# A change to a kernel

A Trainium2 kernel in raw Bass. Each change is traced through the code before it is run; then its result is given, and at the end why.

## The kernel

This version passes the check below. Parts that the changes do not touch are left out, as marked.

~~~python
from contextlib import ExitStack
import numpy as np
import concourse.bass as bass
from concourse import mybir
F32 = mybir.dt.float32
F32R = mybir.dt.float32r
I32 = mybir.dt.int32
U8 = mybir.dt.uint8
BF16 = mybir.dt.bfloat16
ALU = mybir.AluOpType
ACT = mybir.ActivationFunctionType
AX = mybir.AxisListType.X
P = 128
NB = 8
S = 512
NT = 4
D = 256
H = 16
DH = 64
NN = NB * NT
# ... lines 21 to 26 left out
E8, M = 8, 128
NS_E = 2 * NN + E8
CAP = NN * P
F = 512
NS_H = NN + E8 - 1
ROW = D + 2
class Dry:
# ... lines 34 to 38 left out
    def value_load(self, *a, **k):
        return 0
class Counts:
    def __init__(self, nc, ctx):
        self.nc, self.ctx = nc, ctx
        self.sem, self.value, self.real = {}, {}, False
        self.idle, self.over, self.count, self.landed = {True: [], False: []}, set(), {}, []
# ... lines 46 to 55 left out
    def did(self, name, *key):
        step = 16 if name[:2] in ("d_", "i_") else 1
        if not self.real:
            if name not in self.sem:
                self.begin(name)
            assert name not in self.over, name
            i = self.sem[name][0]
            self.count[i] += step
            assert key not in self.value[name], (name, key)
            self.value[name][key] = self.count[i]
        return self.sem[name][1], step
    def mark(self):
        self.landed.append([(name, *list(v)[-1]) for name, v in self.value.items() if name[:2] in ("d_", "i_")])
    def retire(self, last, kept=()):
        for name in list(self.sem):
            if name not in self.over and self.born[name] <= last and not name.startswith(kept):
                self.over.add(name)
                self.idle[name[:2] == "i_"].append(self.sem[name])
# ... lines 74 to 76 left out
    def wait_ge(self, *conds):
        if not self.c.real:
            return
        want = {}
        flat = list(conds)
        while flat:
            x = flat.pop(0)
            if isinstance(x, list):
                flat = x + flat
            elif x is not None:
                i, sem = self.c.sem[x[0]]
                v = self.c.value[x[0]][x[1:]]
                if v > max(self.seen.get(i, 0), want.get(i, (0, 0))[0]):
                    want[i] = (v, sem)
        for i, (v, sem) in want.items():
            self.e.wait_ge(sem, v)
            self.seen[i] = v
class Cell:
    def __init__(self, ap, *over):
        self.ap, self.over = ap, list(over)
class Use:
    def __init__(self, i, cell):
        self.i, self.ap, self.room = i, cell.ap, cell.over
class Ring:
    def __init__(self, cells):
        self.cells = [c if isinstance(c, Cell) else Cell(c) for c in cells]
        self.n, self.taken = 0, {}
    def take(self, key, *over):
        if key not in self.taken:
            i = self.n % len(self.cells)
            self.n += 1
            self.taken[key] = Use(i, self.cells[i])
            self.cells[i].over = list(over)
        return self.taken[key]
    def of(self, key):
        return self.taken[key] if key in self.taken else Use(0, self.cells[0])
# ... lines 113 to 117 left out
        at = (self.pos + 31) // 32 * 32
# ... lines 119 to 130 left out
def at(name, *key):
    return (name, *key)
# ... lines 133 to 194 left out
def head_steps(b):
# ... lines 196 to 198 left out
    for i in range(NT + 3):
        parts = []
        if i >= 3:
            parts.append((head_back(b, i - 3), 3))
        if i < NT:
            parts.append((head_front(b, i), 2))
        if 1 <= i <= NT:
            parts.append((head_middle(b, i - 1), 11))
# ... lines 207 to 217 left out
def order_one():
# ... lines 219 to 244 left out
    for m in range(last + 2):
        if m >= half and m - half < CLEARS:
            out.append(("clear", m - half))
        if m == FOLD_AT:
            out.append(("fold_value",))
        if m % half == 1 and m // half + 1 < NB:
            side.append([pre_steps(m // half + 1), 0.18, 0.0])
        if m >= half + 2 and (m - 2) % half == 0:
# ... lines 253 to 255 left out
            side.append(hd)
# ... lines 257 to 265 left out
def setup_one(k, nc, ins):
    k.split = (k.hi - 160000) // 32 * 32
    sb, top = Arena(nc, k.base, k.split), Arena(nc, k.split, k.hi)
# ... lines 269 to 280 left out
    k.bias = top("bias", [P, H, 1280])
# ... lines 282 to 316 left out
    k.ob.cells[0].over = [at("nvwo_mm", 0)]
# ... lines 318 to 321 left out
    for cell in k.prod.cells:
        cell.over = [at("wn1", 0), at("wn1", 1)]
    for step, *key in k.order1 + k.tail1:
        if step in ("hs", "hv"):
# ... lines 326 to 331 left out
    k.rS = Ring([k.ps[:, i, :] for i in (0, 1, 2, 3)])
    k.rM = Ring([k.ps[:, i, :] for i in (4, 7)])
    k.acc = [k.ps[:, i, :] for i in (5, 6)]
# ... lines 335 to 337 left out
def sync_one(k, sp, w):
    ins, did = k.ins, k.c.did
# ... lines 340 to 343 left out
    once("ident", cols(k.ident), ins["c_ident"])
# ... lines 345 to 353 left out
def sync_rest(k, sp):
    ins, did = k.ins, k.c.did
# ... lines 356 to 367 left out
    once("bq", cols(k.bq), row(ins["attn_bq"]))
# ... lines 369 to 373 left out
    once("bout", cols(k.bout), row(ins["attn_bout"]))
def sync_one_steps(k, sp, w, order):
    ins, did = k.ins, k.c.did
# ... lines 377 to 407 left out
def tensor_one(k, pe, w, order):
    did, ident = k.c.did, k.ident
    for step, *key in order:
        if step == "turn_x":
# ... lines 412 to 414 left out
            for t in range(NT):
                w.wait_ge(at("norm_x", b, t))
                i = pe.transpose(m.ap[:, t * P:(t + 1) * P], k.xin[:, t, c * P:(c + 1) * P], ident[:, :])
# ... lines 418 to 465 left out
                          start=False, stop=True, tile_position=(DH * j, 0)).then_inc(*did("S", b, p, t, j))
        elif step == "turn_p":
# ... lines 468 to 473 left out
            for j, (kt, t) in enumerate(LOTS[lot]):
                w.wait_ge(at("exp", b, h // 2, t, h % 2))
                i = pe.transpose(m.ap[:, j * P:(j + 1) * P], pb[:, SEG[t] + kt * P:SEG[t] + (kt + 1) * P], ident[:, :])
            i.then_inc(*did("T", b, h, lot))
        elif step == "turn_r":
# ... lines 479 to 481 left out
            for t in range(NT):
                i = pe.transpose(r.ap[:, t * P:(t + 1) * P], k.rcw.of((b, p)).ap[:, t, :], ident[:, :])
# ... lines 484 to 504 left out
        elif step == "pn_turn":
# ... lines 506 to 509 left out
            for j in range(2):
                i = pe.transpose(m.ap[0:2 * HB, j * P:(j + 1) * P], pn.ap[:, j, :, :].rearrange("p u h -> p (u h)"), ident[:, :])
# ... lines 512 to 522 left out
        elif step == "turn_h":
# ... lines 524 to 526 left out
            for t in range(NT):
                i = pe.transpose(m.ap[:, t * P:(t + 1) * P], k.hn[:, t, c * P:(c + 1) * P], ident[:, :])
# ... lines 529 to 548 left out
        elif step == "turn_o":
# ... lines 550 to 553 left out
            for c in range(2):
                i = pe.transpose(m.ap[:, c * P:(c + 1) * P], o.ap[:, c * P:(c + 1) * P], ident[:, :])
# ... lines 556 to 564 left out
def vector_one(k, dv, w, order):
    did = k.c.did
    rM, rS = k.rM, k.rS
    for step, *key in order:
# ... lines 569 to 607 left out
        elif step == "score":
# ... lines 609 to 614 left out
            for j in range(2):
                h = 2 * p + j
                w.wait_ge(at("S", b, p, t, j))
                dv.tensor_tensor_reduce(pb.ap[:, j, SEG[t]:SEG[t] + n], rS.of(("S", b, p, t, j)).ap[:, 0:n],
                                        k.bias[:, h, CAUSAL[t]:CAUSAL[t + 1]], -1.0, sn.ap[:, t, h:h + 1], ALU.add, ALU.min,
# ... lines 620 to 660 left out
        elif step in ("hs", "hv"):
# ... lines 662 to 694 left out
    did = k.c.did
# ... lines 696 to 731 left out
def load_bias(k, e, g):
    fv = k.ins["fside"].rearrange("h (t p) k -> t p h k", p=P)
    for t in range(NT):
        e.dma_start(k.bias[:, 2 * g:2 * g + 2, CAUSAL[t]:CAUSAL[t + 1]],
                    fv[t][:, 2 * g:2 * g + 2, 0:P * (t + 1)]).then_inc(*k.c.did(f"d_bias{g}", t))
def scalar_one(k, ac, w, order):
    did = k.c.did
    rM, rS = k.rM, k.rS
    for step, *key in order:
# ... lines 741 to 745 left out
        elif step == "norm_x":
            b, n = key[0], k.lnx[0]
            w.wait_ge(at("lnx_nm", b))
            for t in range(NT):
                ac.activation(k.xin[:, t, :], k.xin[:, t, :], ACT.Identity, bias=k.nmr[:, t:t + 1],
# ... lines 751 to 784 left out
        elif step == "soft":
# ... lines 786 to 788 left out
            for j in range(2):
                part = pb.ap[:, j, ALL[t][0]:ALL[t][1]]
                w.wait_ge(at("ttr", b, p, t, j))
                ac.activation(part, part, ACT.Exp, bias=ms[:, 0, j, t:t + 1], scale=-1.0,
# ... lines 793 to 814 left out
        elif step == "lat":
# ... lines 816 to 819 left out
            ac.activation(k.latT[0:DH, :], rM.of(("lat", b)).ap[0:DH, :], ACT.Identity, bias=k.bd[:, :]).then_inc(*did("latT", b))
# ... lines 821 to 838 left out
def gpsimd_one(k, po, w, order):
    did = k.c.did
    for step, *key in order:
        if step == "causal":
            g = key[0]
            w.wait_ge(at(f"d_bias{g}", NT - 1))
            for t in range(NT):
                d = k.bias[:, 2 * g:2 * g + 2, CAUSAL[t] + P * t:CAUSAL[t + 1]]
# ... lines 847 to 862 left out
        elif step in ("hs", "hv"):
# ... lines 864 to 885 left out
def order_tail():
# ... lines 887 to 901 left out
    for n, part in enumerate(two):
        out += part + chain[:1]
        chain = chain[1:]
        if n % 4 != 3:
            out.append(next(share))
# ... lines 907 to 920 left out
def setup_two(k, nc, ins):
    sb, low = Arena(nc, k.split, k.hi), Arena(nc, k.base + 17 * 1024, k.split)
# ... lines 923 to 930 left out
    k.before = sb("ew_before", [P, E8, E8])
# ... lines 932 to 967 left out
    k.bank = [Cell(k.ps[:, i, :]) for i in range(8)]
    k.rR, k.rL, k.rG = Ring([k.bank[0], k.bank[5], k.bank[6]]), Ring(k.bank[2:3]), Ring([k.bank[1], k.bank[3]])
    k.rC = Ring(k.bank[0:1])
    k.rU, k.rD = Ring([k.bank[5], k.bank[6]]), Ring(k.bank[0:1])
# ... lines 972 to 990 left out
def sync_two(k, sp, w, order):
    did, ins = k.c.did, k.ins
    def load(name, i, dst, src):
        sp.dma_start(dst, src).then_inc(*did("d_" + name, i))
    for step, *key in order:
        if step == "e_weights":
            load("router", 0, cols(k.wt), ins["moe_wt"].rearrange("(c p) e -> p c e", p=P))
            load("router", 1, cols(k.wg), ins["moe_wg"])
            load("router", 2, cols(k.cT), ins["condT"][:, 0:NB])
            load("router", 3, cols(k.before), ins["c_before"])
            for b in range(NB - 1):
                w.wait_ge([at(f"d_x1_{t % 2}", b, t) for t in range(NT)])
                load(f"ex1_{b}", 0, k.ex1[:, b * NT:(b + 1) * NT, :], k.x1d[b * NT:(b + 1) * NT].rearrange("t p d -> p t d"))
            load("shared", 0, cols(k.sg), ins["sh_gate"].rearrange("(c p) m -> p c m", p=P))
            load("shared", 1, cols(k.su), ins["sh_up"].rearrange("(c p) m -> p c m", p=P))
            load("shared", 2, cols(k.sd), ins["sh_down"].rearrange("(c p) m -> p c m", p=P))
            load("tables", 0, cols(k.upper), ins["c_upper"])
            load("tables", 1, cols(k.thr), ins["c_thr"][:, 0:2 * NN])
            load("tables", 2, cols(k.iota), ins["c_iota"][:, 0:NS_E])
            load("tables", 3, cols(k.place), ins["c_place"])
            load("ec2", 0, cols(k.ec2), row(ins["ln2_b"]))
        elif step == "mha_load":
            w.wait_ge(at("x1", NB - 1, NT - 1))
            load("mw", 0, cols(k.mwqk), ins["wi_qk"].rearrange("(c p) n -> p c n", p=P))
            load("mw", 7, cols(k.mwv), ins["wi_v"].rearrange("(c p) n -> p c n", p=P))
            load("mw", 1, cols(k.mbqk), ins["bi_qk"])
            load("mw", 2, cols(k.mbv), row(ins["bi"][2 * D:3 * D]))
            load("mw", 3, cols(k.mwo), ins["wo2"].rearrange("(c p) n -> p c n", p=P))
            load("mw", 4, cols(k.mbo), row(ins["bo2"]))
            load("mw", 5, cols(k.mg1), row(ins["ln1_g"]))
            load("mw", 6, cols(k.mb1), row(ins["ln1_b"]))
            w.wait_ge(at("d_yd0", 0))
            load("m_x0", 0, cols(k.mx), k.yd[0:NT].rearrange("t p d -> p t d"))
# ... lines 1024 to 1035 left out
        elif step == "keep":
            b = key[0]
            w.wait_ge(at("e_keep", b))
            load("x1c", b, k.x1c[b * NT:(b + 1) * NT].rearrange("t p d -> p t d"), k.ex1[:, b * NT:(b + 1) * NT, :])
# ... lines 1040 to 1045 left out
def tensor_two(k, pe, w, order):
    did, ident = k.c.did, k.ident
    for step, *key in order:
# ... lines 1049 to 1052 left out
        elif step == "r_turn":
            b = key[0]
            for c in range(2):
                m = route_ring(k, b).take(("turn", b, c), at("e_xT", b, c))
                w.wait_ge(at(f"d_ex1_{b}", 0) if b < NB - 1 else at("x1", b, NT - 1), m.room)
                for t in range(NT):
                    i = pe.transpose(m.ap[:, t * P:(t + 1) * P], k.ex1[:, b * NT + t, c * P:(c + 1) * P], ident[:, :])
# ... lines 1060 to 1067 left out
        elif step == "r_back":
# ... lines 1069 to 1075 left out
            for t in range(NT):
                n = b * NT + t - LOT[g][0]
                i = pe.transpose(m.ap[:, n * E8:(n + 1) * E8], l.ap[:, t * P:(t + 1) * P], ident[0:E8, 0:E8])
# ... lines 1079 to 1109 left out
        elif step == "mha_load":
            for i, cell in ((4, k.rM.cells[0]), (7, k.rM.cells[1])):
                k.bank[i].over = list(cell.over)
            k.rR.cells, k.rR.n = [k.bank[0], k.bank[4]], 0
            k.rD.cells, k.rD.n = [k.bank[7], k.bank[2]], 0
        elif step == "expert":
            j = key[0]
            if j < NS_E // 2:
# ... lines 1118 to 1122 left out
                for u in range(2):
                    for c in range(2):
                        i = pe.transpose(m.ap[:, (2 * u + c) * P:(2 * u + c + 1) * P], x.ap[:, u, c * P:(c + 1) * P], ident[:, :])
                i.then_inc(*did("e_sT_t", j))
            if 0 <= j - 1 < NS_E // 2:
                n = j - 1
                w.wait_ge(at("e_te1", 0))
                for u in range(2):
                    k.ereg[n, u] = pe.value_load(k.tei[0:1, 2 * n + u:2 * n + u + 1], min_val=0, max_val=E8 - 1)
                t, m = k.esT.of(n), k.rG.take(("e", n), at("e_ml", n))
                w.wait_ge(at("e_sT", n), at("d_gu", 2 * E8 - 1), m.room)
                for u in range(2):
                    for c in range(2):
                        i = pe.matmul(m.ap[:, u * D:(u + 1) * D], t.ap[:, u, c, :],
                                      k.gu[:, bass.ds(k.ereg[n, u], 1), c * D:(c + 1) * D].rearrange("p o f -> p (o f)"),
                                      start=(c == 0), stop=(c == 1))
                i.then_inc(*did("e_gu", n))
            if 0 <= j - 3 < NS_E // 2:
# ... lines 1141 to 1143 left out
                for u in range(2):
                    i = pe.matmul(m.ap[:, u * D:(u + 1) * D], a.ap[:, u, :],
                                  k.dn[:, bass.ds(k.ereg[n, u], 1), :].rearrange("p o f -> p (o f)"), start=True, stop=True)
                i.then_inc(*did("e_o", n))
            if 0 <= j - 2 < NS_E // 2:
# ... lines 1149 to 1151 left out
                for u in range(2):
                    i = pe.transpose(m.ap[:, u * P:(u + 1) * P], q.ap[:, 0, u, :], ident[:, :])
                i.then_inc(*did("e_aT_t", n))
def vector_two(k, dv, w, order):
    did = k.c.did
    for step, *key in order:
# ... lines 1158 to 1164 left out
        elif step in ("r_soft", "r_rank", "r_cnt", "r_oh"):
            route(k, dv, w, step, key[0])
        elif step == "gate":
# ... lines 1168 to 1170 left out
            col = lambda i: k.esm[:, i, n0:n1]
# ... lines 1172 to 1180 left out
            dv.tensor_tensor(col(3), gates[0], gates[1], ALU.add).then_inc(*did("gate_s", g, 0))
            w.wait_ge(at("gate_s", g, 0))
            dv.tensor_scalar(col(3), col(3), 1e-20, None, ALU.add).then_inc(*did("gate_s", g, 1))
            w.wait_ge(at("gate_s", g, 1))
            dv.reciprocal(col(2), col(3)).then_inc(*did("gate_s", g, 2))
            w.wait_ge(at("gate_s", g, 2))
            for u in range(2):
                dv.tensor_tensor(gates[u], gates[u], col(2), ALU.mult)
# ... lines 1189 to 1224 left out
def count(k, dv, w, g):
    did = k.c.did
# ... lines 1227 to 1239 left out
    inc, exc, row = c[a], c[1 - a], c[2]
# ... lines 1241 to 1255 left out
    dv.tensor_tensor(row[:, :, :], exc[:, :, :], wide8(k.place[:, 0:E8], n), ALU.add).then_inc(*did("c_row", g, 0))
    w.wait_ge(at("c_row", g, 0))
    dv.tensor_tensor(row[:, :, :], row[:, :, :], oh, ALU.mult).then_inc(*did("c_row", g, 1))
    w.wait_ge(at("c_row", g, 1))
    dv.tensor_reduce(k.spos[:, n0:n1, :].rearrange("p t u -> p (t u)"), row[:, :, :], AX, ALU.add).then_inc(*did("c_row", g, 2))
# ... lines 1261 to 1264 left out
    did = k.c.did
# ... lines 1266 to 1299 left out
def places(k, dv, w, g):
    did = k.c.did
    n0, n1 = LOT[g]
    n, row = 2 * (n1 - n0), k.cum[g][2]
    oh = k.oh[:, n0:n1, :, :].rearrange("p t u x -> p (t u) x")
    w.wait_ge(at("s_base", 0))
    dv.tensor_tensor(row[:, :, :], k.exc[g][:, :, :], wide8(k.tot[:, 3, :], n), ALU.add).then_inc(*did("p_row", g, 0))
    w.wait_ge(at("p_row", g, 0))
    dv.tensor_tensor(row[:, :, :], row[:, :, :], oh, ALU.mult).then_inc(*did("p_row", g, 1))
    w.wait_ge(at("p_row", g, 1))
    dv.tensor_reduce(k.spos[:, n0:n1, :].rearrange("p t u -> p (t u)"), row[:, :, :], AX, ALU.add).then_inc(*did("p_row", g, 2))
    w.wait_ge(at("p_row", g, 2))
    dv.tensor_copy(k.epos[:, :].rearrange("p (u t) -> p t u", u=2)[:, n0:n1, :], k.spos[:, n0:n1, :]).then_inc(*did("e_posi", g))
def route(k, dv, w, step, g):
    did = k.c.did
# ... lines 1315 to 1317 left out
    col = lambda i: k.esm[:, i, n0:n1]
    wide = lambda i: k.esm[:, i, n0:n1].unsqueeze(2).broadcast_to([P, GT, E8])
    c0, c1 = k.cmp[:, 0, 0:GT, :, :], k.cmp[:, 1, 0:GT, :, :]
    if step == "r_soft":
        w.wait_ge(at("e_lgc", g))
        dv.tensor_reduce(col(0), lv, AX, ALU.max).then_inc(*did("r_s", g, 0))
        w.wait_ge(at("r_s", g, 0))
        dv.tensor_tensor(lv, lv, wide(0), ALU.subtract).then_inc(*did("r_s", g, 1))
    elif step == "r_rank":
        w.wait_ge(at("r_exp", g))
        dv.tensor_reduce(col(1), lv, AX, ALU.add).then_inc(*did("r_r", g, 0))
        w.wait_ge(at("r_r", g, 0))
        dv.reciprocal(col(2), col(1)).then_inc(*did("r_r", g, 1))
# ... lines 1331 to 1351 left out
def scalar_two(k, ac, w, order):
    did = k.c.did
    for step, *key in order:
# ... lines 1355 to 1362 left out
        elif step == "r_score":
# ... lines 1364 to 1366 left out
            ac.activation(l.ap[:, :], route_ring(k, b).of(("score", b)).ap[0:E8, :], ACT.Identity, bias=k.cs[:, b:b + 1], scale=0.5).then_inc(*did("e_lgT", b))
# ... lines 1368 to 1402 left out
def gpsimd_two(k, po, w, order):
    did = k.c.did
    for step, *key in order:
        if step == "scatter":
            n = key[0]
            w.wait_ge(at("c_pos", lot(n // NT)), at("d_ze", CLEARS - 1), at(f"d_ex1_{n // NT}", 0) if n < NN - NT else at("x1", NB - 1, NT - 1))
            for u in range(2):
                po.indirect_dma_start(k.xed, bass.IndirectOffsetOnAxis(ap=k.sposi[:, n, u:u + 1], axis=0),
                                      k.ex1[:, n, :], None).then_inc(*did("i_sc", n, u))
        elif step == "expert":
            j = key[0]
            def fetch(n):
                x = k.exs.of(n)
                w.wait_ge(at("gix", 0), at("i_sc", NN - 1, 1), x.room)
                for u in range(2):
                    po.indirect_dma_start(x.ap[:, u, :], None, k.xed,
                                          bass.IndirectOffsetOnAxis(ap=k.gix[:, 2 * n + u:2 * n + u + 1], axis=0)).then_inc(*did(f"i_exs{n % 4}", n, u))
# ... lines 1420 to 1445 left out
def period(b):
# ... lines 1447 to 1456 left out
    for s in range(SLOTS):
# ... lines 1458 to 1460 left out
        if 0 <= b < NB and i < SLOTS * NB:
            out[s].append(("m_st", b, g, t, 1 - half))
        elif b == NB - 1 and half == 0:
            out[s] += [("m_st", b, g, t, 1), ("m_st", b, g, t, 0)]
        if 0 <= i < SLOTS * NB:
            out[s].append(("m_max",) + score(i))
        v = n - 3
        if v >= 0 and v % 2 == 0 and v // 32 < NB:
            out[s].append(("m_av", v // 32, v % 32 // 8, v % 8 // 2))
            if v % 8 == 6:
                out[s].append(("m_of", v // 32, v % 32 // 8))
        if s % 8 == 3 and 0 <= n - 11 < 32 * NB:
            out[s].append(("m_back", (n - 11) // 32, (n - 11) % 32 // 8))
        if s % 8 == 4 and 0 <= n + 4 < 32 * NB:
            out[s].append(("m_split", (n + 4) // 32, (n + 4) % 32 // 8))
# ... lines 1476 to 1485 stand in the diff
        out[3].append(("h_load", 0))
        out[17].append(("h_load", 1))
        for i in range(HLOT[0][1] // NT):
            for j, x in enumerate(("h_turn", "h_score", "h_back")):
                out[6 + 3 * i + j].append((x, i))
        out[25].append(("h_gate", 0))
        out[27].append(("h_count", 0))
    if b < 0:
        del out[:FIRST]
    if b == NB:
        del out[4:]
        out[2].append(("h_turn", NB - 2))
        out.append(last_rows(iter([("h_scatter", n) for n in range(*HLOT[0])])))
# ... lines 1499 to 1508 left out
    out += [("f_out", b, 1), ("h_gate", 1), ("f_norm", b, 0)] + some(1)
    out += [("f_out", b, 2), ("f_norm", b, 1)] + some(1) + [("f_out", b, 3), ("f_norm", b, 2), ("f_norm", b, 3)]
    return out + [("h_turn", b), ("h_count", 1)] + list(lots) + [("h_scatter", n) for n in range(*HLOT[1])]
def order_three():
    out = [("m_init",)] + [x for part in fetch_steps(0).values() for x in part]
    out += [("m_fill",), ("p_turn", 0, 0), ("p_turn", 0, 1), ("p_x", 1)]
    out += [("p_qk", 0, 0, 0), ("p_qk", 0, 0, 1), ("p_gather", 1, 0), ("p_qk", 0, 1, 0), ("p_qk", 0, 1, 1), ("p_gather", 1, 1)]
    out += [("p_v", 0, 0), ("p_v", 0, 1), ("m_banks",)] + period(-1)
    for b in range(NB + 1):
        out += period(b)
    out += [("h_score", NB - 1), ("h_back", NB - 1), ("h_gate", HLAST), ("h_count", HLAST)]
    return out + [("h_scatter", n) for n in range(*HLOT[HLAST])] + [("h_slots",)]
# ... lines 1521 to 1528 stand in the diff
    k.myg = Ring([sb(f"m_yg{i}", [P, D]) for i in range(4)])
    at_q = sb.pos
    sb.pos += 4 * S * 4
    ring = [[None] * 6 for _ in range(3)]
    at_cells = {}
    for pair in ((2, 3), (4, 5), (0, 1)):
        if pair == (4, 5):
            sb.pos += 2 * S * 4
        at_cells[pair] = sb.pos
        for cells, name in zip(ring, ("m_qa", "m_qb", "m_kb")):
            for i in pair:
                cells[i] = sb(f"{name}{i}", [P, S], F32R)
    k.qa, k.qb, k.kb = [Ring(cells) for cells in ring]
    at_v = sb.pos
    k.va = Ring([sb(f"m_va{i}", [P, NT, H, 32]) for i in range(2)])
    for i in range(2):
        k.va.cells[i].over = [at("m_va1", i)]
    k.mmx = Ring([sb(f"m_mx{i}", [P, NT, P]) for i in range(2)])
    for i in range(2):
        k.mmx.cells[i].over = [at("m_mx0", i)]
# ... lines 1549 to 1553 left out
    k.of = sb("m_of", [P, S])
# ... lines 1555 to 1560 left out
    k.qM, k.qS = Ring([k.ps[:, 6, :]]), Ring([k.ps[:, 0:2, :], k.ps[:, 2:4, :]])
    k.qE, k.qO = Ring([k.ps[:, 4:6, :]]), Ring([k.ps[:, 7, :]])
    k.qL = Ring(k.qS.cells[1:2])
    k.qP = Ring([k.ps[:, i, :] for i in (4, 5, 6, 7)])
    done = [at("m_exp", NB - 1, G4 - 1, NT - 1, j) for j in range(2)]
    k.qF = Ring([Cell(k.ps[:, 4, :], done), Cell(k.ps[:, 5, :], done), Cell(k.ps[:, 7, :], at("m_of", NB - 1, G4 - 1)), k.qM.cells[0]])
# ... lines 1567 to 1582 left out
def sync_three(k, sp, w, order):
    did, ins = k.c.did, k.ins
    for step, *key in order:
# ... lines 1586 to 1599 left out
            w.wait_ge(at(f"d_kh{kb.i}", b, g, 3))
            for j in range(4):
                sp.dma_start(bits(qa)[high[j], :], bits(qb)[low[j], :]).then_inc(*did(f"d_ql{qa.i}", b, g, j))
        elif step == "p_keep":
            b = key[0]
            w.wait_ge(at("m_ga", b, NT - 1, 1))
            sp.dma_start(k.yd[b * NT:(b + 1) * NT].rearrange("t p d -> p t d"), cols(k.mx)).then_inc(*did("d_myd", b))
        elif step == "f_load":
            b, t = key
            z = k.zb[t].of((b, t))
            w.wait_ge(z.room, at("d_myd", b))
            sp.dma_start(z.ap[:, :], k.yd[b * NT + t]).then_inc(*did(f"d_mz{t}", b, t))
        elif step == "f_norm" and key[0] < NB - 2:
# ... lines 1613 to 1626 stand in the diff
        if step == "p_turn":
            b, c = key
            m = prep_ring(k, "turn", b, c).take(("turn", b, c), at("m_yT", b, c))
            w.wait_ge(at("m_ga", b, NT - 1, 1), m.room)
            for t in range(NT):
                i = pe.transpose(one_bank(m.ap)[:, t * P:(t + 1) * P], k.mx[:, t, c * P:(c + 1) * P], ident[:, :])
            i.then_inc(*did("m_tr", b, c))
        elif step == "p_qk":
            b, g, h = key
            m = prep_ring(k, "qk", b, g).take(("qk", b, g, h), at("m_qkc", b, g, h))
            w.wait_ge(at("m_yT", b, 1), at("d_mw", 6), m.room)
            for c in range(2):
                i = pe.matmul(one_bank(m.ap)[:, 0:D], k.mwqk[:, c, g * P:(g + 1) * P], k.yT[:, c, h * D:(h + 1) * D],
# ... lines 1640 to 1651 left out
        elif step == "m_neg":
# ... lines 1653 to 1655 left out
            for t in range(NT):
                i = pe.transpose(one_bank(m.ap)[:, t * P:(t + 1) * P], x.ap[:, t, :], ident[:, :])
            i.then_inc(*did("m_mT", b, g))
        elif step == "m_st":
# ... lines 1660 to 1663 left out
            elif half:
                if len(k.qE.cells) == 1:
                    k.qE.cells.append(Cell(k.ps[:, 2:4, :], [at("m_max", b, G4 - 1, NT - 1, j) for j in range(2)]))
                scores(k, pe, w, [], [(b, g, kt, 1), (b, g, kt, 0)])
        elif step == "m_banks":
            k.qE.cells[0].over = k.qP.cells[0].over + k.qP.cells[1].over
            k.qM.cells[0].over = list(k.qP.cells[2].over)
            k.qO.cells[0].over = list(k.qP.cells[3].over)
# ... lines 1672 to 1682 left out
        elif step == "m_back":
# ... lines 1684 to 1686 left out
            for t in range(NT):
                i = pe.transpose(m.ap[:, t * P:(t + 1) * P], k.of[:, t * P:(t + 1) * P], ident[:, :])
            i.then_inc(*did("m_ofT", b, g))
        elif step == "f_turn":
# ... lines 1691 to 1693 left out
            for c in range(2):
                i = pe.transpose(m.ap[:, c * P:(c + 1) * P], ot.ap[:, t, 8 * c:8 * c + 8, :], ident[:, :])
# ... lines 1696 to 1704 left out
    did, last = k.c.did, {}
# ... lines 1706 to 1745 left out
    did = k.c.did
# ... lines 1747 to 1803 left out
def scalar_three(k, ac, w, order):
    did, ins = k.c.did, k.ins
    for step, *key in order:
# ... lines 1807 to 1815 left out
        elif step == "p_qk":
# ... lines 1817 to 1821 left out
            ac.activation(qa.ap[:, half], m, ACT.Identity, bias=k.mbq[:, g:g + 1], scale=k.mbqk[:, G4:G4 + 1]).then_inc(*did("m_qh", b, g, h))
            w.wait_ge(z.room)
            ac.activation(z.ap[:, half], m, ACT.Identity, bias=k.mbq[:, g:g + 1], scale=k.mbqk[:, G4:G4 + 1]).then_inc(*did("m_qkc", b, g, h))
# ... lines 1825 to 1845 left out
def gpsimd_three(k, po, w, order):
    did = k.c.did
    for step, *key in order:
        if step == "p_gather":
# ... lines 1850 to 1852 left out
            for u in range(2):
# ... lines 1854 to 1856 left out
                po.indirect_dma_start(y.ap[:, :], None, k.yed, bass.IndirectOffsetOnAxis(ap=k.epos[:, n:n + 1], axis=0)).then_inc(*did(f"i_mg{y.i}", b, t, u))
# ... lines 1858 to 1887 left out
            z = k.zb[t].of((b, t))
            w.wait_ge(at("m_xn", b, t))
            po.tensor_tensor(z.ap[:, :], z.ap[:, :], k.mg1[:, :], ALU.mult).then_inc(*did("m_lg", b, t))
            w.wait_ge(at("m_lg", b, t))
            if b >= NB - 2:
                w.wait_ge(scored(NB - 1, 1))
            out = z.ap[:, :] if b < NB - 2 else k.x2b[b][:, t, 0:D]
            po.tensor_tensor(out, z.ap[:, :], k.mb1[:, :], ALU.add).then_inc(*did("m_lb", b, t))
HLOT = ((0, NN - 2 * NT), (NN - 2 * NT, NN - NT), (NN - NT, NN))
HLAST = len(HLOT) - 1
HX, HZ, HG = 10, 6, 4
def hlot(b):
    return max(0, b - (NB - 3))
# ... lines 1901 to 1907 stand in the diff
    k.hsm = e["w"]("h_sm", [P, 13, NN, 4])
    k.hlg = e["mx"]("h_lg", [P, NN, 12])
    k.hlgT = Ring([e["x"](f"h_lgT{i}", [12, S]) for i in range(2)])
    k.cw = e["mx"]("h_cw", [P, NN, E8])
    k.hoh = e["mx"]("h_oh", [P, NN, E8])
    k.hcum = [[e["v0"](f"h_cum{g}{i}", [P, n1 - n0, E8]) for i in range(3)] for g, (n0, n1) in enumerate(HLOT)]
    k.hmore = e["v0"]("h_more", [P, E8, NN])
    k.hin = e["v0"]("h_in", [P, NS_H, E8])
    k.hin2 = e["q"]("h_in2", [P, NS_H, E8])
    k.htot = e["v0"]("h_tot", [P, HLAST + 4, E8])
    k.hte = e["v0"]("h_te", [P, 5, NS_H])
    k.hgix = e["v0"]("h_gix", [P, NS_H], I32)
    k.htei = e["v0"]("h_tei", [P, NS_H], I32)
    k.hspos = e["v0"]("h_spos", [P, NN])
    k.hsposi = e["v0"]("h_sposi", [P, NN], I32)
    k.wgx = e["end"]("hw_gx", [P, 2, 12])
    k.bgx = e["end"]("hw_bgx", [12, 1])
    k.hbefore = e["end"]("hw_before", [P, E8, E8])
    k.hupper = e["end"]("hw_upper", [P, P])
    k.hthr = e["end"]("hw_thr", [P, NN])
    k.hiota = e["end"]("hw_iota", [P, NS_H])
    k.hplace = e["end"]("hw_place", [P, E8 + 1])
    k.hones = e["end"]("h_ones", [P, P])
    k.b2 = sb("hw_b2", [P, E8 * D])
# ... lines 1932 to 1938 stand in the diff
    k.lnh = ln_tiles(sb, "h_ln", 3)
    free = score(SLOTS * (NB - 1) + LEAD - 2)
    bank = [Cell(k.ps[:, i, :], at("m_max", *free) if i < 2 else None) for i in range(8)]
# ... lines 1942 to 1948 stand in the diff
    def load(name, i, dst, src):
        sp.dma_start(dst, src).then_inc(*did("d_" + name, i))
    for step, *key in order:
        if step == "h_tables":
            load("gx", 0, k.wgx[:, :, 0:4], ins["w_group"].rearrange("(c p) g -> p c g", p=P))
            load("bg", 0, k.bgx[0:4, :], ins["b_group"].rearrange("(n o) -> n o", o=1))
            load("bx", 0, k.bgx[4:12, :], ins["b_expert"].rearrange("(n o) -> n o", o=1))
            for g in range(4):
                for c in range(2):
                    load("gx", 1 + 2 * g + c, k.wgx[:, c, 4 + 2 * g:6 + 2 * g], ins["w_expert"][g, c * P:(c + 1) * P, :])
            load("htab", 0, cols(k.hbefore), ins["c_before"])
            load("htab", 1, cols(k.hupper), ins["c_upper"])
            load("htab", 2, cols(k.hthr), ins["c_thr"][:, 0:NN])
            load("htab", 3, cols(k.hiota), ins["c_iota"][:, 0:NS_H])
            load("htab", 4, cols(k.hplace), ins["c_place"])
        elif step == "h_load":
            w.wait_ge(scored(NB - 1, 1) if key[0] else scored(NB - 2, G4 - 1))
            w.wait_ge(at("m_v", NB - 1, NT - 1), at("m_ga", NB - 1, NT - 1, 1))
            for b in (NB - 3,) if key[0] else range(NB - 3):
                w.wait_ge([at(f"d_x2_{t}", b, t) for t in range(NT)])
                load(f"hx2{b}", 0, k.x2b[b][:, :, 0:D], k.x2d[b * NT:(b + 1) * NT].rearrange("t p d -> p t d"))
# ... lines 1970 to 1975 stand in the diff
    did, ident = k.c.did, k.ident
    for step, *key in order:
        if step == "h_turn":
            b = key[0]
            for c in range(2):
                m = k.hA.take(("turn", b, c), at("h_xT", b, c))
                w.wait_ge(at(f"d_hx2{b}", 0) if b < NB - 2 else at("m_lb" if b < NB - 1 else "m_lv", b, NT - 1), m.room)
                for t in range(NT):
                    i = pe.transpose(m.ap[:, t * P:(t + 1) * P], k.x2b[b][:, t, c * P:(c + 1) * P], ident[:, :])
                i.then_inc(*did("h_tr", b, c))
        elif step == "h_score":
            b = key[0]
            m, xt = k.hA.take(("score", b), at("h_lgT", b)), k.hxT.of(b)
# ... lines 1989 to 1992 left out
        elif step == "h_back":
# ... lines 1994 to 2000 left out
            for t in range(NT):
                n = b * NT + t - HLOT[g][0]
                i = pe.transpose(m.ap[:, n * 12:(n + 1) * 12], l.ap[:, t * P:(t + 1) * P], ident[0:12, 0:12])
# ... lines 2004 to 2012 left out
        elif step == "h_expert":
            j = key[0]
            if j < NS_H:
                if j == 0:
                    for n in range(NS_H):
                        k.hxs.take(n, at("h_sT_t", n), at("h_z", n), at(f"i_hxg{n % HG}", n), at(f"i_out{n % HZ}", n))
                x, m = k.hxs.of(j), k.hX.take(("e", j), at("h_sT", j))
                w.wait_ge(at(f"i_hxs{j % HX}", j), m.room)
                for c in range(2):
                    i = pe.transpose(m.ap[:, c * P:(c + 1) * P], x.ap[:, c * P:(c + 1) * P], ident[:, :])
                i.then_inc(*did("h_sT_t", j))
            if 0 <= j - 1 < NS_H:
# ... lines 2025 to 2051 stand in the diff
        if step == "h_tables":
            dv.memset(k.hones[:, :], 1.0).then_inc(*did("h_ones", 0))
        elif step == "h_gate":
            gating(k, dv, w, key[0])
        elif step == "h_count":
            hcount(k, dv, w, key[0])
        elif step == "h_slots":
            hslots(k, dv, w)
        elif step == "h_expert":
            j = key[0]
            if 0 <= j - 1 < NS_H:
# ... lines 2063 to 2078 stand in the diff
                dv.tensor_tensor(z.ap[:, :], k.hD.of(("e", n)).ap[:, 0:D], k.b2[:, bass.ds(k.hreg_v[n] * D, D)], ALU.add).then_inc(*did("h_yb", n))
                w.wait_ge(at("h_yb", n), at(f"i_hxs{n % HX}", n))
                dv.scalar_tensor_tensor(z.ap[:, :], z.ap[:, :], x[:, D:D + 1], x[:, 0:D], ALU.mult, ALU.add).then_inc(*did("h_z", n))
                w.wait_ge(at("h_z", n))
                dv.bn_stats(l["st"][:, i, :], z.ap[:, :]).then_inc(*did("h_st", n))
                w.wait_ge(at("h_st", n))
                dv.bn_aggr(l["mv"][:, i, :], l["st"][:, i, :]).then_inc(*did("h_ag", n))
                w.wait_ge(at("h_ag", n), at("d_g2", 0))
                dv.tensor_scalar(l["ve"][:, i:i + 1], l["mv"][:, i:i + 1, 1], EPS, None, ALU.add).then_inc(*did("h_ve", n))
                dv.scalar_tensor_tensor(z.ap[:, :], z.ap[:, :], l["mv"][:, i, 0:1], k.g2[:, :], ALU.subtract, ALU.mult).then_inc(*did("h_cen", n))
def hcount(k, dv, w, g):
    did = k.c.did
    n0, n1 = HLOT[g]
# ... lines 2092 to 2133 left out
def hslots(k, dv, w):
    did = k.c.did
# ... lines 2136 to 2155 left out
    dv.tensor_tensor(k.hin[:, :, :], slot.unsqueeze(2).broadcast_to([P, NS_H, E8]), wide8(first, NS_H),
# ... lines 2157 to 2159 left out
    dv.tensor_tensor(k.hin2[:, :, :], k.hin[:, :, :], wide8(tot, NS_H), ALU.mult).then_inc(*did("hs_in2", 0))
    w.wait_ge(at("hs_te", 0))
    dv.tensor_tensor(k.hin[:, :, :], k.hin[:, :, :], wide8(first, NS_H), ALU.mult).then_inc(*did("hs_in", 1))
# ... lines 2163 to 2169 left out
    dv.tensor_copy(k.htei[:, :], te).then_inc(*did("h_tei", 0))
# ... lines 2171 to 2176 left out
def gating(k, dv, w, g):
    did = k.c.did
# ... lines 2179 to 2182 left out
    col = lambda i: s_[:, i, :, 0]
# ... lines 2184 to 2190 left out
    dv.tensor_reduce(col(0), gl, AX, ALU.max)
# ... lines 2192 to 2196 left out
    dv.tensor_reduce(col(2), gl, AX, ALU.add)
    dv.tensor_reduce(quad(3), xl, AX, ALU.add).then_inc(*did("hg_add", g))
    w.wait_ge(at("hg_add", g))
    dv.reciprocal(col(4), col(2))
# ... lines 2201 to 2205 left out
    dv.tensor_reduce(col(6), gl, AX, ALU.max).then_inc(*did("hg_top", g))
# ... lines 2207 to 2230 left out
def scalar_four(k, ac, w, order):
    did, ins = k.c.did, k.ins
    for step, *key in order:
# ... lines 2234 to 2237 left out
            for c in range(2):
                w.wait_ge(at("h_tr", b, c), xt.room)
                ac.activation(xt.ap[c][:, :], k.hA.of(("turn", b, c)).ap, ACT.Copy).then_inc(*did("h_xT", b, c))
        elif step == "h_score":
            b = key[0]
            l = k.hlgT.take(b, at("h_lgb", b))
            w.wait_ge(at("h_lg", b), at("d_myd", NB - 1), at("m_tr", NB - 1, 1), l.room)
            ac.activation(l.ap[:, :], k.hA.of(("score", b)).ap[0:12, :], ACT.Identity, bias=k.bgx[:, 0:1]).then_inc(*did("h_lgT", b))
        elif step == "h_gate":
            g = key[0]
            l = k.hlg[:, HLOT[g][0]:HLOT[g][1], :]
            w.wait_ge(at("hg_sub", g))
            ac.activation(l, l, ACT.Exp).then_inc(*did("hg_exp", g))
# ... lines 2251 to 2264 stand in the diff
        if step == "h_scatter":
            n = key[0]
            w.wait_ge(at("h_gs", n // NT), at("h_id", n // NT), at("hc_pos", hlot(n // NT)))
            po.indirect_dma_start(k.xhd, bass.IndirectOffsetOnAxis(ap=k.hsposi[:, n:n + 1], axis=0), k.x2b[n // NT][:, n % NT, :],
                                  None).then_inc(*did("i_hsc", n))
        elif step == "h_expert":
            j = key[0]
            def fetch(n):
                x = k.hxs.of(n)
                w.wait_ge(at("hgix", 0), at("i_hsc", NN - 1), x.room)
                po.indirect_dma_start(x.ap[:, :], None, k.xhd, bass.IndirectOffsetOnAxis(ap=k.hgix[:, n:n + 1], axis=0)).then_inc(*did(f"i_hxs{n % HX}", n))
# ... lines 2276 to 2296 stand in the diff
ONE = frozenset("x_last turn_h lat q2 kv2 hs hs_soft hs_sum hv hv_end turn_o x1".split())
class Kernel:
    def __init__(self, nc, ctx, ins, out):
        self.nc, self.ins, self.out = nc, ins, out
        self.c = Counts(nc, ctx)
        self.fence = ctx.enter_context(nc.semaphore("fence"))
        self.ps = ctx.enter_context(nc.psum_tensor("ps", [P, 8, 512], F32))
        self.x1d = nc.dram_tensor("x1_scratch", [NN, P, D], F32).ap()
        self.x2d = nc.dram_tensor("x2_scratch", [NN, P, D], F32).ap()
        self.x1c = nc.dram_tensor("x1c_scratch", [NN, P, D], F32).ap()
        self.xhd = nc.dram_tensor("xh_scratch", [E8 * CAP, ROW], F32).ap()
        self.xed = nc.dram_tensor("xe_scratch", [E8 * CAP, D], F32).ap()
        self.lo, self.hi = nc.sbuf_base, nc.sbuf_usable_end
        sb = Arena(nc, self.lo, self.hi)
        self.ident = sb("ident", [P, P])
# ... lines 2312 to 2315 left out
        self.ereg, self.hreg, self.hreg_v = {}, {}, {}
# ... lines 2317 to 2320 left out
def row(v):
    return v.rearrange("(o n) -> o n", o=1).broadcast_to([P, v.shape[0]])
# ... lines 2323 to 2423 left out
    before = np.tril(np.ones((8, 8), np.float32), -1)
# ... lines 2425 to 2433 left out
def side_by_side(q, key):
    both = np.stack([v.reshape(*v.shape[:-1], H, 16) for v in (q, key)], -2)
    return np.ascontiguousarray(both.reshape(*q.shape[:-1], 2 * D))
def layout(inputs):
    a = {k: np.ascontiguousarray(v) for k, v in inputs.items()}
    col = lambda v, n: np.ascontiguousarray(v.reshape(n, P).T)
# ... lines 2440 to 2442 left out
    t = {
        "x": a["x"], "fside": a["fside_16xSxS_0"], "cond": a["cond_64"], "mask": a["mask_BxS_bk0"].view(np.int32),
        "g_in": col(a["L0_cond_g_in"], 2), "g_out": col(a["L0_cond_g_out"], 2),
        "null_bias": a["L0_cond_null_attn_bias"], "cond_wq": a["L0_cond_Wq"], "cond_wkv": a["L0_cond_Wkv"],
        "cond_wo": a["L0_cond_Wo"],
        "attn_wq": a["L0_attn_Wq"], "attn_bq": a["L0_attn_bq"], "attn_wdown": a["L0_attn_Wdown"],
        "attn_bdown": a["L0_attn_bdown"], "attn_wup": a["L0_attn_Wup"], "attn_bup": a["L0_attn_bup"],
        "attn_wout": a["L0_attn_Wout"], "attn_bout": a["L0_attn_bout"],
        "condT": np.ascontiguousarray(a["cond_64"].T),
        "moe_wt": np.ascontiguousarray(a["L0_cond2_wt"].T), "moe_wg": np.ascontiguousarray(a["L0_cond2_wg"].T),
        "moe_gate": a["L0_cond2_w_gate"], "moe_up": a["L0_cond2_w_up"], "moe_down": a["L0_cond2_w_down"],
        "sh_gate": a["L0_cond2_sw_gate"], "sh_up": a["L0_cond2_sw_up"], "sh_down": a["L0_cond2_sw_down"],
        "wi_qk": side_by_side(wi[0:D].T, wi[D:2 * D].T), "wi_v": np.ascontiguousarray(wi[2 * D:3 * D].T), "bi": bi,
        "bi_qk": np.ascontiguousarray(np.concatenate([side_by_side(bi[0:D], bi[D:2 * D]).reshape(NT, P).T, rows], 1)),
        "wo2": np.ascontiguousarray(a["L0_ffn_out_proj_w"].T), "bo2": a["L0_ffn_out_proj_b"],
# ... lines 2458 to 2464 stand in the diff
def kernel(**inputs):
    import concourse.bacc as bacc
    from concourse.bass_utils import run_bass_kernel_spmd
    arrays = layout({k: np.asarray(v) for k, v in inputs.items()})
    nc = bacc.Bacc("TRN2", target_bir_lowering=False, num_devices=1, dynamic_dma_scratch_size=4096)
    ins = {k: nc.dram_tensor("in_" + k, v.shape, mybir.dt.from_np(v.dtype), kind="ExternalInput").ap()
           for k, v in arrays.items()}
    out = nc.dram_tensor("out_y", (NB, S, D), F32, kind="ExternalOutput").ap()
    build(nc, ins, out)
    r = run_bass_kernel_spmd(nc, [{"in_" + k: v for k, v in arrays.items()}], core_ids=[0])
    return r.results[0]["out_y"]
~~~

## The check

Each version is built for the chip and then run in the instruction-level simulator with its race detector on. The run must end, and the outputs must be finite and agree with the reference within bounds. A version can fail by a data race, a semaphore race, a deadlock, NaN or inf, wrong values, a read of memory that it has not written, or a refusal by the build. The simulator fills memory that was never written with NaN and refuses most reads of bytes that still belong to an earlier tile. The race detector takes semaphore waits and drains, with what follows from them, as order. Queue order serves between TensorE's matmuls and transposes, except in the row-tile case below; on another engine it does not order a compute instruction's write after an earlier compute instruction's read, whatever the distance. It also counts as data races, when nothing orders them, two engines on one PSUM bank and 32-partition quadrant, reads included; two matmuls from different row tiles of one tiling mode into one bank and quadrant; and two Pool instructions in which different Q7 cores both read or both write the same 16 partitions, the cores being counted from each operand's start partition. A wait on an engine's compute instruction covers its earlier compute instructions. Most reads of SBUF or PSUM bytes last written under another tensor's name are refused, padding included.

## Change 1, to the kernel above

~~~diff
--- before.py
+++ after.py
@@ -1476,10 +1476,10 @@
         if s % 8 == 5 and 0 <= n + 3 < 32 * NB:
             out[s].append(("m_neg", (n + 3) // 32, (n + 3) % 32 // 8))
         out[s] += more[s]
-    load = [x for e in range(E8) for x in (("g_w1", e), ("g_w2", e))] + [("g_b1",)]
+    load = [("g_w2", e) for e in range(E8)] + [("g_b1",)]
     for i, x in enumerate(load):
-        if i // 4 == b - 1:
-            out[4 + 8 * (i % 4)].append(x)
+        if i // 2 == b - 1:
+            out[4 + 16 * (i % 2)].append(x)
     if b == NB - 2:
         out[30].append(("h_tables",))
     if b == NB - 1:
@@ -1521,8 +1521,8 @@
 def setup_three(k, nc, ins):
     sb = Arena(nc, k.end2, k.hi)
     k.order3 = order_three()
-    k.w1, k.w2 = sb("hw_w1", [P, E8, 2 * F]), sb("hw_w2", [P, E8, 4 * D])
-    k.b1 = sb("hw_b1", [P, E8 * F])
+    k.w2 = sb("hw_w2", [P, E8, 4 * D])
+    k.b1 = sb("hw_b1", [P, E8 * 4])
     k.mbq = sb("m_bq", [P, G4])
     at_y = (sb.pos + 31) // 32 * 32
     k.yT = sb("m_yT", [P, 2, S])
@@ -1613,14 +1613,11 @@
             b, t = key
             w.wait_ge(at("m_lb", b, t))
             sp.dma_start(k.x2d[b * NT + t], k.zb[t].of((b, t)).ap[:, :]).then_inc(*did(f"d_x2_{t}", b, t))
-        elif step == "g_w1":
-            x = key[0]
-            sp.dma_start(k.w1[:, x, :].rearrange("p (c f) -> p c f", c=2), ins["w1"][x].rearrange("(c p) f -> p c f", p=P)).then_inc(*did("d_hw", x, 0))
         elif step == "g_w2":
             x = key[0]
             sp.dma_start(k.w2[:, x, :].rearrange("p (c d) -> p c d", c=4), ins["w2"][x].rearrange("(c p) d -> p c d", p=P)).then_inc(*did("d_hw", x, 1))
         elif step == "g_b1":
-            sp.dma_start(k.b1[:, :], row(ins["b1"].rearrange("x f -> (x f)"))).then_inc(*did("d_hw", E8, 0))
+            sp.dma_start(k.b1[:, :], ins["b1"]).then_inc(*did("d_hw", E8, 0))
 def tensor_three(k, pe, w, order):
     did, ident = k.c.did, k.ident
     for step, *key in order:
@@ -1901,7 +1898,7 @@
 def count_ring(k, g):
     return k.hX if g == 1 else k.hA
 def order_four():
-    return [("h_more",)] + [("h_expert", j) for j in range(NS_H + 5)] + [("h_end",)]
+    return [("h_more",)] + [("h_expert", j) for j in range(NS_H + 4)] + [("h_end",)]
 def setup_four(k, nc, ins):
     k.order4 = order_four()
     e, sb = k.early, Spaces(*k.spare)
@@ -1932,7 +1929,7 @@
     k.g2 = sb("hw_g2", [P, D])
     k.hsT = Ring([sb(f"h_sT{i}", [P, 2, P]) for i in range(3)])
     k.hxs = Ring([sb(f"h_xs{i}", [P, ROW]) for i in range(HX)])
-    k.hhb = Ring([sb(f"h_hb{i}", [P, F]) for i in range(2)])
+    k.w1 = Ring([sb(f"hw_w1{i}", [P, 2, F]) for i in range(3)])
     k.hhT = Ring([sb(f"h_hT{i}", [P, 4, P]) for i in range(2)])
     k.hz = Ring([sb(f"h_z{i}", [P, D]) for i in range(HZ)])
     k.hxg = Ring([sb(f"h_xg{i}", [P, D]) for i in range(HG)])
@@ -1942,7 +1939,7 @@
     for i in (2, 3):
         bank[i].over = [at("m_exp", NB - 1, G4 - 1, NT - 1, j) for j in range(2)]
     k.hA, k.hB = Ring(bank[0:1]), Ring(bank[1:2])
-    k.hX, k.hH, k.hT4, k.hD = [Ring(bank[i:i + 2]) for i in (0, 2, 4, 6)]
+    k.hX, k.hH, k.hD = Ring(bank[0:2]), Ring([Cell(k.ps[:, i:i + 2, :], *bank[i].over) for i in (2, 4)]), Ring(bank[6:8])
     k.exch, k.inch = [None] * len(HLOT), [None] * len(HLOT)
 def sync_four(k, sp, w, order):
     did, ins = k.c.did, k.ins
@@ -1970,6 +1967,14 @@
         elif step == "h_more":
             load("b2", 0, cols(k.b2), row(ins["b2"].rearrange("x d -> (x d)")))
             load("g2", 0, cols(k.g2), row(ins["ln2_g"]))
+        elif step == "h_expert":
+            j = key[0]
+            for n in range(3) if j == 0 else [j + 2]:
+                if n < NS_H:
+                    t = k.w1.take(n, at("h_h", n, 3))
+                    w.wait_ge(at("h_tei", 0), t.room)
+                    r = sp.value_load(k.htei[0:1, n:n + 1], min_val=0, max_val=E8 - 1)
+                    sp.dma_start(t.ap[:, :, :], ins["w1"][bass.ds(r, 1)].rearrange("o (c p) f -> p (o c) f", p=P)).then_inc(*did(f"d_w1{n % 3}", n))
         elif step == "h_end":
             w.wait_ge([at(f"i_out{n % HZ}", n) for n in range(NS_H - HZ, NS_H)])
 def tensor_four(k, pe, w, order):
@@ -2025,27 +2030,23 @@
                 n = j - 1
                 w.wait_ge(at("h_tei", 0))
                 k.hreg[n] = pe.value_load(k.htei[0:1, n:n + 1], min_val=0, max_val=E8 - 1)
-                t, m = k.hsT.of(n), k.hH.take(("e", n), at("h_hb", n))
-                w.wait_ge(at("h_sT", n), at("d_hw", E8, 0), m.room)
-                for c in range(2):
-                    i = pe.matmul(m.ap, t.ap[:, c, :], k.w1[:, bass.ds(k.hreg[n], 1), c * F:(c + 1) * F].rearrange("p o f -> p (o f)"),
-                                  start=(c == 0), stop=(c == 1))
-                i.then_inc(*did("h_h", n))
-            if 0 <= j - 3 < NS_H:
-                n = j - 3
+                t, m = k.hsT.of(n), k.hH.take(("e", n), at("h_relu", n, 3))
+                w.wait_ge(at("h_sT", n), at(f"d_w1{n % 3}", n), m.room)
+                for f in range(4):
+                    for c in range(2):
+                        i = pe.matmul(m.ap[:, f // 2, f % 2 * P:(f % 2 + 1) * P],
+                                      k.w1.of(n).ap[:, c, f * P:(f + 1) * P],
+                                      t.ap[:, c, :], start=(c == 0), stop=(c == 1))
+                    if f % 2:
+                        i.then_inc(*did("h_h", n, f))
+            if 0 <= j - 2 < NS_H:
+                n = j - 2
                 t, m = k.hhT.of(n), k.hD.take(("e", n), at("h_yb", n))
-                w.wait_ge(at("h_relu", n), m.room)
+                w.wait_ge(at("h_relu", n, 3), at("d_hw", E8 - 1, 1), m.room)
                 for f in range(4):
                     i = pe.matmul(m.ap[:, 0:D], t.ap[:, f, :], k.w2[:, bass.ds(k.hreg[n], 1), f * D:(f + 1) * D].rearrange("p o f -> p (o f)"),
                                   start=(f == 0), stop=(f == 3))
                 i.then_inc(*did("h_o", n))
-            if 0 <= j - 2 < NS_H:
-                n = j - 2
-                q, m = k.hhb.of(n), k.hT4.take(("e", n), at("h_relu", n))
-                w.wait_ge(at("h_hb", n), m.room)
-                for f in range(4):
-                    i = pe.transpose(m.ap[:, f * P:(f + 1) * P], q.ap[:, f * P:(f + 1) * P], ident[:, :])
-                i.then_inc(*did("h_hT_t", n))
 def vector_four(k, dv, w, order):
     did = k.c.did
     for step, *key in order:
@@ -2063,16 +2064,13 @@
                 n = j - 1
                 w.wait_ge(at("h_tei", 0))
                 k.hreg_v[n] = dv.value_load(k.htei[0:1, n:n + 1], min_val=0, max_val=E8 - 1)
-                q = k.hhb.take(n, at("h_hT_t", n))
-                w.wait_ge(at("h_h", n), at("d_hw", E8, 0), q.room)
-                dv.tensor_tensor(q.ap[:, :], k.hH.of(("e", n)).ap, k.b1[:, bass.ds(k.hreg_v[n] * F, F)], ALU.add).then_inc(*did("h_hb", n))
-            if 0 <= j - 4 < NS_H:
-                n = j - 4
+            if 0 <= j - 3 < NS_H:
+                n = j - 3
                 z, l = k.hz.of(n), k.lnh[n // 2 % 3]
                 w.wait_ge(at("h_cen", n), at("h_rs", n), at(f"i_hxg{n % HG}", n))
                 dv.scalar_tensor_tensor(z.ap[:, :], z.ap[:, :], l["rs"][:, n % 2:n % 2 + 1], k.hxg.of(n).ap[:, :], ALU.mult, ALU.add).then_inc(*did("h_res", n))
-            if 0 <= j - 3 < NS_H:
-                n = j - 3
+            if 0 <= j - 2 < NS_H:
+                n = j - 2
                 i, l, x = n % 2, k.lnh[n // 2 % 3], k.hxs.of(n).ap
                 z = k.hz.take(n, at(f"i_out{n % HZ}", n))
                 w.wait_ge(at("h_o", n), at("d_b2", 0), z.room)
@@ -2251,14 +2249,17 @@
         elif step == "h_expert":
             j = key[0]
             if j < NS_H:
-                t = k.hsT.take(j, at("h_h", j))
+                t = k.hsT.take(j, at("h_h", j, 3))
                 w.wait_ge(at("h_sT_t", j), t.room)
                 ac.activation(t.ap[:, :, :], k.hX.of(("e", j)).ap[:, 0:D].rearrange("p (c k) -> p c k", c=2), ACT.Copy).then_inc(*did("h_sT", j))
-            if 0 <= j - 2 < NS_H:
-                n = j - 2
-                t = k.hhT.take(n, at("h_o", n))
-                w.wait_ge(at("h_hT_t", n), t.room)
-                ac.activation(t.ap[:, :, :], k.hT4.of(("e", n)).ap.rearrange("p (f k) -> p f k", f=4), ACT.Relu).then_inc(*did("h_relu", n))
+            if 0 <= j - 1 < NS_H:
+                n = j - 1
+                w.wait_ge(at("h_tei", 0))
+                r = ac.value_load(k.htei[0:1, n:n + 1], min_val=0, max_val=E8 - 1)
+                t, m = k.hhT.take(n, at("h_o", n)), k.hH.of(("e", n))
+                for f in range(4):
+                    w.wait_ge(at("h_h", n, f // 2 * 2 + 1), at("d_hw", E8, 0), t.room)
+                    ac.activation(t.ap[:, f, :], m.ap[:, f // 2, f % 2 * P:(f % 2 + 1) * P], ACT.Relu, bias=k.b1[:, bass.ds(r * 4 + f, 1)]).then_inc(*did("h_relu", n, f))
 def gpsimd_four(k, po, w, order):
     did = k.c.did
     for step, *key in order:
@@ -2276,21 +2277,21 @@
             if j == 0:
                 for n in range(3):
                     fetch(n)
-            if 0 <= j - 5 < NS_H:
-                n = j - 5
+            if 0 <= j - 4 < NS_H:
+                n = j - 4
                 w.wait_ge(at("h_res", n), at(f"i_out{(n - 1) % HZ}", n - 1) if n else None)
                 po.indirect_dma_start(k.out.rearrange("b s d -> (b s) d"), bass.IndirectOffsetOnAxis(ap=k.hxs.of(n).ap[:, D + 1:D + 2].bitcast(I32), axis=0),
                                       k.hz.of(n).ap[:, :], None).then_inc(*did(f"i_out{n % HZ}", n))
             if j + 3 < NS_H:
                 fetch(j + 3)
-            if 0 <= j - 1 < NS_H:
-                n = j - 1
+            if j < NS_H:
+                n = j
                 x, r = k.hxs.of(n), k.hxg.take(n, at("h_res", n))
                 w.wait_ge(at(f"i_hxs{n % HX}", n), r.room)
                 po.indirect_dma_start(r.ap[:, :], None, k.x1c.rearrange("t p d -> (t p) d"),
                                       bass.IndirectOffsetOnAxis(ap=x.ap[:, D + 1:D + 2].bitcast(I32), axis=0)).then_inc(*did(f"i_hxg{n % HG}", n))
-            if 0 <= j - 3 < NS_H:
-                n = j - 3
+            if 0 <= j - 2 < NS_H:
+                n = j - 2
                 i, l = n % 2, k.lnh[n // 2 % 3]
                 w.wait_ge(at("h_ve", n), at("mhalf", 0))
                 po.tensor_tensor(l["rs"][:, i:i + 1], l["ve"][:, i:i + 1], k.mhalf[:, 0:1], ALU.pow).then_inc(*did("h_rs", n))
@@ -2458,7 +2459,7 @@
         "ln1_g": a["L0_ffn_ln1_g"], "ln1_b": a["L0_ffn_ln1_b"], "ln2_g": a["L0_ffn_ln2_g"], "ln2_b": a["L0_ffn_ln2_b"],
         "w_group": a["L0_ffn_w_group"], "b_group": a["L0_ffn_b_group"],
         "w_expert": a["L0_ffn_w_expert"], "b_expert": a["L0_ffn_b_expert"].reshape(8),
-        "w1": a["L0_ffn_w1"], "b1": a["L0_ffn_b1"], "w2": a["L0_ffn_w2"], "b2": a["L0_ffn_b2"],
+        "w1": a["L0_ffn_w1"], "b1": col(a["L0_ffn_b1"].reshape(-1), E8 * 4), "w2": a["L0_ffn_w2"], "b2": a["L0_ffn_b2"],
     }
     t.update(constants())
     return t
~~~

### Trace

1. Hunks in order.
- `period`: the `g_w1` loads leave the list; 9 items are placed two per period at slots 4 and 20.
- `setup_three`: `k.w1` is removed; `k.b1` shrinks to [128, 32].
- `sync_three`: `g_w1` is removed; `g_b1` loads `ins["b1"]` directly, still on `d_hw` key (8, 0).
- `order_four`: `h_expert` runs j = 0..NS_H+3 = 42, with NS_H = 39.
- `setup_four`: ring `hhb` is replaced by ring `k.w1`, three tiles [128, 2, 512] fp32.
- Banks: `hH` becomes two fresh two-bank cells (banks 2-3, 4-5); `hT4` is gone; `hX` 0-1 and `hD` 6-7 stay.
- `sync_four`: new per-slot w1 DMA with a register index, semaphores `d_w1{n % 3}`.
- `tensor_four`: the first matmul gives the transposed hidden layer, `h_h` keys (n, 1) and (n, 3); the down matmul moves to j-2; the transposes go.
- `vector_four`: the bias add goes; stages move to j-3 and j-2.
- `scalar_four`: four Relu activations at j-1 with bias `k.b1[:, ds(r*4+f, 1)]`.
- `gpsimd_four`: stages move one earlier.
- `layout`: `b1` becomes `col(..., 32)`.

2. Load schedule. i // 2 == b-1 places w2 experts 0,1 at b=1, up to 6,7 at b=4, and `g_b1` (i=8) at b=5, slot 4. Slot 20 lies below slot 30, which the unchanged code uses. `d_hw` counts, above the semaphore's value when `d_hw` begins: key (7,1) is 128, key (8,0) is 144, the full total.

3. Does `at("d_hw", E8 - 1, 1)` prove that all w2 landed? It asks for 128 of 144 on a semaphore shared by nine DMAs. The printed `g_w2` and `g_b1` branches carry no wait. The Trainium skill, "DMA: Bandwidth & Descriptors", warns that a later DMA's increments can fill such a count. The wait is harmless if TensorE already knows 144. It stands in one call with `at("h_relu", n, 3)`. Every Relu is preceded on ScalarE by `at("d_hw", E8, 0)`, so `h_relu` (0, 3) implies 144. In `wait_ge`, `want` is a dict filled in argument order, so the `h_relu` wait is emitted first and the 128 wait second. When the 128 wait executes, all nine increments are ordered before it through ScalarE. The data is covered and the wait cannot be met by a partial set. Whether the detector still objects to an intermediate value, the Trainium skill does not say.

4. The w1 ring. j=0 takes n=0,1,2 with empty rooms; j=1 takes n=3 in cell 0 with room `h_h` (0,3); j=36 takes n=38 in cell 2 with room `h_h` (35,3). Each `d_w1{i}` has one DMA in flight: load n+3 waits `h_h` (n,3), which follows TensorE's wait on `d_w1` key n. The values, each 16 above the one before, are exact. `h_h` (n,3) sits on the last of the eight matmuls, and matmuls complete in program order, so all reads of the tile are covered. `htei` is read after `at("h_tei", 0)`. The names `d_w10..d_w12` do not collide with any printed name.

5. First writes of the w1 tiles. They come from `Spaces(*k.spare)`, as do `b2` and `g2`, which `h_more` loads on the same queue with no printed wait before them. What frees the spare ranges before phase four is in lines left out, and so is the definition of `k.spare`. The new load additionally waits `h_tei`, near the end of the routing chain. Demand rises by 3×4096 − 2×2048 = 8192 bytes per partition, while phase three frees 32768 for w1 and 16384 − 128 for b1; the total cannot be formed.

6. Values. lhsT `w1[:, c, f*128:(f+1)*128]` is [d chunk, hidden chunk], rhs `t.ap[:, c, :]` is [d chunk, token], so the output is [hidden, token], the layout the old transposes produced. `col(v, 32)` gives b1[p, j] = flat[128j + p]; flat index e·512 + f·128 + p makes j = 4e + f, matching `r * 4 + f`, maximum 31. relu(h + b1) is unchanged. The source view `"o (c p) f -> p (o c) f"` yields [128, 2, 512].

7. PSUM within a slot. f=0,1 go to the first bank (columns 0-127, 128-255), f=2,3 to the second. `start=True` for f=1 clears the bank's written-bits after group f=0 has closed, and bits only, so f=0's data stays. ScalarE reads f=0,1 after `h_h` (n,1), while TensorE writes the other bank; f=2,3 wait `h_h` (n,3). Reuse at n+2 has room `h_relu` (n,3), which covers the three earlier Relus. No two engines share a bank at once.

8. First use of the `hH` cells. Cell 0 copies `bank[2].over`, `m_exp` of the last scores, equal to `bank[3].over`. Before the change bank 2 was the first `hH` cell with the same wait. Cell 1 gets `*[None]`, the same as banks 4 and 5 had under `hT4`. Their last readers in `qF` (the `f_out` chain) precede `x2`, routing and `h_tei`, on which TensorE waits before these matmuls. The copy would lose a later `take` on `bank[2..5]`; the printed routing rings `hA`, `hB` and `hX` use banks 0 and 1 only.

9. Removed waits. TensorE loses `at("d_hw", E8, 0)`, handled in step 3. VectorE loses `d_hw`, `h_h` and `q.room`; it no longer reads b1 or `hH`, and `hreg_v[n]`, set at j=n+1, is used at j=n+2. `hreg[n]` on TensorE likewise.

10. Deadlock, stage by stage. TensorE j: transpose j, mm1 j-1, mm2 j-2. mm1(n) needs `h_sT` n (ScalarE step n), `h_relu` (n-2) and w1 n, all earlier. ScalarE j: copy j, then Relu j-1, which needs `h_h` from TensorE step j and `h_o` (j-3) from step j-1. mm2(j-2) needs Relu from ScalarE step j-1. Pool j: out(j-4) needs `h_res` from VectorE step j-1; fetch(j+3) has room from slot j-7; `hxg`(j) has room `h_res` (j-4), four cells; `h_rs`(j-2) needs `h_ve` from VectorE step j, which first does `h_res`(j-3) needing `h_rs`(j-3) from Pool step j-1. No cycle. The last out, n=38, is j=42, inside the range. The VectorE and Pool stages that use `lnh` moved together, so the `lnh` reuse distances are unchanged.

11. Operand legality. The Relu reads PSUM and writes SBUF. Its bias is a [128, 1] fp32 pointer whose start address sits in a register. The Trainium skill, "SBUF — State Buffer", treats register-held start addresses as existing, and the offset is a multiple of 4 bytes; it does not say whether a bias pointer may use one. Register use: `sp.value_load` and `ac.value_load` run 39 times each, plus four derived addresses per slot on ScalarE, each with a short life. The budget is not printed. The `hsT`, `hhT` and w1 tiles are each written under their own name before the first read.

12. Weighing. No certain fault follows from the printed lines. The open risks, in order met: a build refusal of the register-indexed bias or of registers or space, then a complaint about the 128 wait on `d_hw`. The riskiest new access is the w2 read behind that wait, closed by `at("h_relu", n, 3)` together with ScalarE's `at("d_hw", E8, 0)`. The forecast is a pass.

Verdict before the run: it passes the check (chance of passing: 57 in 100).

### Result

The version passed the check. It also gave the right result on a Trainium2 chip.

## Why change 1 passed

A near version failed with a data race:

~~~text
PsumBankConflict: PSUM bank conflict (core 0): Activation READ(ps) and the earlier PE WRITE(ps) both use PSUM bank 2, partitions 0-31, and nothing orders them: the earlier instruction is PE instruction #8489 and engine Activation is only synchronized with PE instructions through #8483.
Prior Instruction I-13606 :  PE Matmult out=[dt.float32@ps_set+1408:[[4096, 128], [1, 128]]] in=[dt.float32@h_sT0_312_set+128:[[256, 128], [1, 128]], dt.float32@hw_w10_325_set+896:[[1024, 128], [1, 128]]] start_tensor_calc=False stop_tensor_calc=True tile_size=(128, 128) tile_position=(0, 0)  update:S[s101]++1
[cut]
~~~

From that version to this one:

~~~diff
--- before.py
+++ after.py
@@ -1940,5 +1940,5 @@
         bank[i].over = [at("m_exp", NB - 1, G4 - 1, NT - 1, j) for j in range(2)]
     k.hA, k.hB = Ring(bank[0:1]), Ring(bank[1:2])
-    k.hX, k.hH, k.hD = Ring(bank[0:2]), Ring(bank[2:6]), Ring(bank[6:8])
+    k.hX, k.hH, k.hD = Ring(bank[0:2]), Ring([Cell(k.ps[:, i:i + 2, :], *bank[i].over) for i in (2, 4)]), Ring(bank[6:8])
     k.exch, k.inch = [None] * len(HLOT), [None] * len(HLOT)
 def sync_four(k, sp, w, order):
@@ -2035,8 +2035,9 @@
                 for f in range(4):
                     for c in range(2):
-                        i = pe.matmul(m.ap[:, f * P:(f + 1) * P],
+                        i = pe.matmul(m.ap[:, f // 2, f % 2 * P:(f % 2 + 1) * P],
                                       k.w1.of(n).ap[:, c, f * P:(f + 1) * P],
                                       t.ap[:, c, :], start=(c == 0), stop=(c == 1))
-                    i.then_inc(*did("h_h", n, f))
+                    if f % 2:
+                        i.then_inc(*did("h_h", n, f))
             if 0 <= j - 2 < NS_H:
                 n = j - 2
@@ -2258,6 +2259,6 @@
                 t, m = k.hhT.take(n, at("h_o", n)), k.hH.of(("e", n))
                 for f in range(4):
-                    w.wait_ge(at("h_h", n, f), at("d_hw", E8, 0), t.room)
-                    ac.activation(t.ap[:, f, :], m.ap[:, f * P:(f + 1) * P], ACT.Relu, bias=k.b1[:, bass.ds(r * 4 + f, 1)]).then_inc(*did("h_relu", n, f))
+                    w.wait_ge(at("h_h", n, f // 2 * 2 + 1), at("d_hw", E8, 0), t.room)
+                    ac.activation(t.ap[:, f, :], m.ap[:, f // 2, f % 2 * P:(f % 2 + 1) * P], ACT.Relu, bias=k.b1[:, bass.ds(r * 4 + f, 1)]).then_inc(*did("h_relu", n, f))
 def gpsimd_four(k, po, w, order):
     did = k.c.did
~~~

The tightest place is the hand-over in PSUM from the first matmul to the Relu. The rule comes from the check's statement and from the Trainium skill, "PSUM — Partial Sum Buffer": two engines on one bank and quadrant collide, even on different columns.

The near version used `Ring(bank[2:6])`, one bank per slot, with chunks at `m.ap[:, f * P:(f + 1) * P]`, and ScalarE waited per chunk on `at("h_h", n, f)`. The message shows PE #8489 writing `ps_set+1408` = 1024 + 384, which is bank 2, chunk f=3, closing matmul. ScalarE was synchronized only through #8483, six PE instructions earlier. With two matmuls per chunk that is likely chunk f=0's increment, so the reader is likely the first Relu; the message does not print it.

The passing version gives each slot two banks, with f=0,1 in the first and f=2,3 in the second. `if f % 2:` increments after the last matmul into each bank, and `at("h_h", n, f // 2 * 2 + 1)` waits for key 1, 1, 3, 3. ScalarE enters a bank only after TensorE has finished it, and the room `at("h_relu", n, 3)` holds slot n+2 out until all four reads end. The chip run also gave the right result.

The trace in hindsight. The forecast was right. Step 7 decided it, with the bank split and the waits on `h_h` (n,1) and (n,3); step 12 ranked the w2 read as riskiest, whereas the near version broke at step 7's place. Step 8 is right that `hA`, `hB` and `hX` use banks 0 and 1 only, as `bank[0:1]`, `bank[1:2]` and `bank[0:2]` show, but its "precede `x2`" rested on left-out lines. Step 5 (`k.spare`, space) also rested on unprinted lines, and step 11 had no register budget to count against. The result settles the register-indexed bias, registers, space and the 128 wait on `d_hw`: all were accepted.

To carry over. When a change lets ScalarE start reading chunks of a matmul result while TensorE still writes later chunks, map each chunk to its PSUM bank. Check that the reader's wait covers the last write into that bank, not only into its own columns.
